# Pacing the GpSimd row scatters of the routing stage with a scratch fill

A Trainium2 kernel in raw Bass, reviewed for correctness before it was run.

## The reference

~~~python
import numpy as np
import jax
import jax.numpy as jnp
def _softmax(x, axis=-1):
    return jax.nn.softmax(x, axis=axis)
def _gelu(x):
    return jax.nn.gelu(x, approximate=True)
def _silu(x):
    return jax.nn.silu(x)
def _sigmoid(x):
    return jax.nn.sigmoid(x)
def _layernorm(x, axis=-1, eps=1e-05):
    m = jnp.mean(x, axis=axis, keepdims=True)
    v = jnp.var(x, axis=axis, keepdims=True)
    return (x - m) / jnp.sqrt(v + eps)
def _scatter_add(tgt, idx, src, axis=0):
    return tgt.at[idx].add(src)
def _segment_sum(src, seg, n):
    return jax.ops.segment_sum(src, seg, n)
kernel_name = 'mk_adaln_ffn_d2_seqx_r8_8a9123'
def setup_inputs(seed: int=0):
    np.random.seed(seed)
    _w = jnp.asarray
    def _rec_inputs():
        import jax
        import jax.numpy as jnp
        _rk = jax.random.key(seed)
        x = -7.109e-05 + 0.9999 * jax.random.normal(jax.random.fold_in(_rk, 1), (128, 32, 256), jnp.float32)
        _lenS = 32 - jax.random.randint(jax.random.fold_in(_rk, 7), (128,), 0, max(1, 32 // 4) + 1, jnp.int32)
        _lenS2 = 32 - jax.random.randint(jax.random.fold_in(_rk, 8), (128,), 0, max(1, 32 // 4) + 1, jnp.int32)
        itok_B_0_6 = jax.random.randint(jax.random.fold_in(_rk, 11), (128,), 0, 7, jnp.int32)
        itok_B_1_198 = jax.random.randint(jax.random.fold_in(_rk, 12), (128,), 1, 199, jnp.int32)
        return (x, itok_B_0_6, itok_B_1_198)
    x, itok_B_0_6, itok_B_1_198 = _rec_inputs()
    def _L0_cond_setup():
        import jax, jax.numpy as jnp
        import numpy as np
        B, T, D_IN, D_OUT = (16, 256, 256, 256)
        N_ADAPTERS, RANK = (8, 16)
        key = jax.random.key(seed)
        k_x, k_w, k_a, k_b, k_s, k_idx = jax.random.split(key, 6)
        x = jax.random.normal(k_x, (B, T, D_IN), dtype=jnp.float32)
        W = jax.random.normal(k_w, (D_OUT, D_IN), dtype=jnp.float32) * (1.0 / np.sqrt(D_IN))
        A = jax.random.normal(k_a, (N_ADAPTERS, RANK, D_IN), dtype=jnp.float32) * 0.02
        Bm = jax.random.normal(k_b, (N_ADAPTERS, D_OUT, RANK), dtype=jnp.float32) * 0.02
        scalings = jnp.ones((N_ADAPTERS,), dtype=jnp.float32)
        adapter_idx = jax.random.randint(k_idx, (B,), 0, N_ADAPTERS, dtype=jnp.int32)
        return {'x': x, 'W': W, 'A': A, 'Bm': Bm, 'scalings': scalings, 'adapter_idx': adapter_idx}
    _L0_cond_all = _L0_cond_setup()
    _L0_cond_in = {k: v for k, v in _L0_cond_all.items() if k in ('W', 'A', 'Bm', 'scalings')}
    del _L0_cond_all
    def _L0_ffn_setup():
        import jax, jax.numpy as jnp
        import numpy as np
        TOP_K = 2
        NUM_EXPERTS = 8
        ROUTE_SCALE = 1.0
        key = jax.random.key(seed)
        ks = jax.random.split(key, 8)
        bs, slen, dim, hidden, E = (4, 128, 256, 128, NUM_EXPERTS)
        s = 0.02
        return {'x': jax.random.normal(ks[0], (bs, slen, dim), jnp.float32), 'gate_w': jax.random.normal(ks[1], (E, dim), jnp.float32) * s, 'w1': jax.random.normal(ks[2], (E, hidden, dim), jnp.float32) * s, 'w2': jax.random.normal(ks[3], (E, dim, hidden), jnp.float32) * s, 'w3': jax.random.normal(ks[4], (E, hidden, dim), jnp.float32) * s, 'ws1': jax.random.normal(ks[5], (hidden, dim), jnp.float32) * s, 'ws2': jax.random.normal(ks[6], (dim, hidden), jnp.float32) * s, 'ws3': jax.random.normal(ks[7], (hidden, dim), jnp.float32) * s}
    _L0_ffn_all = _L0_ffn_setup()
    _L0_ffn_in = {k: v for k, v in _L0_ffn_all.items() if k in ('gate_w', 'w1', 'w2', 'w3', 'ws1', 'ws2', 'ws3')}
    del _L0_ffn_all
    def _L1_cond_setup():
        import jax, jax.numpy as jnp
        import numpy as np
        B, C, T = (128, 32, 256)
        S, D = (200, 32)
        key = jax.random.key(seed)
        k1, k2, k3 = jax.random.split(key, 3)
        x = jax.random.normal(k1, (B, C, T), dtype=jnp.float32)
        conditions = jax.random.randint(k2, (B,), 0, S, dtype=jnp.int64)
        weights = jax.random.normal(k3, (S, C, D), dtype=jnp.float32) / jnp.sqrt(jnp.float32(C))
        return {'x': x, 'conditions': conditions, 'weights': weights}
    _L1_cond_all = _L1_cond_setup()
    _L1_cond_in = {k: v for k, v in _L1_cond_all.items() if k in ('weights',)}
    del _L1_cond_all
    def _L1_ffn_setup():
        import jax, jax.numpy as jnp
        import numpy as np
        ACT_BITS = 8
        HIDDEN = 256
        INTERMEDIATE = 512
        EPS = 1e-05
        def fwht(x):
            shape = x.shape
            n = shape[-1]
            x = x.reshape(-1, n)
            h = 1
            while h < n:
                x = x.reshape(-1, n // (2 * h), 2, h)
                a, b = (x[:, :, 0, :], x[:, :, 1, :])
                x = jnp.stack((a + b, a - b), axis=2).reshape(-1, n)
                h *= 2
            return (x * (1.0 / np.sqrt(n))).reshape(shape)
        def _ste(x, q):
            return x + jax.lax.stop_gradient(q - x)
        def act_quant(x, bits):
            qb = float(2 ** (bits - 1) - 1)
            scale = qb / jnp.clip(jnp.max(jnp.abs(x), axis=-1, keepdims=True), EPS, None)
            q = jnp.clip(jnp.round(x * scale), -qb, qb) / scale
            return _ste(x, q)
        def weight_quant(w):
            scale = jnp.clip(jnp.mean(jnp.abs(w)), EPS, None)
            q = jnp.clip(jnp.round(w / scale), -1.0, 1.0) * scale
            return _ste(w, q)
        def hbitlinear(x, w, bits):
            xq = act_quant(fwht(x), bits)
            wq = weight_quant(w)
            return jnp.einsum('bsd,fd->bsf', xq, wq)
        key = jax.random.key(seed)
        k1, k2, k3 = jax.random.split(key, 3)
        hidden_states = jax.random.normal(k1, (4, 512, HIDDEN), dtype=jnp.float32)
        w_up = jax.random.normal(k2, (INTERMEDIATE, HIDDEN), dtype=jnp.float32) * 0.02
        w_down = jax.random.normal(k3, (HIDDEN, INTERMEDIATE), dtype=jnp.float32) * 0.02
        return {'hidden_states': hidden_states, 'w_up': w_up, 'w_down': w_down}
    _L1_ffn_all = _L1_ffn_setup()
    _L1_ffn_in = {k: v for k, v in _L1_ffn_all.items() if k in ('w_up', 'w_down')}
    del _L1_ffn_all
    return {'x': x, 'itok_B_0_6': itok_B_0_6, 'itok_B_1_198': itok_B_1_198, 'L0_cond_W': _L0_cond_in['W'], 'L0_cond_A': _L0_cond_in['A'], 'L0_cond_Bm': _L0_cond_in['Bm'], 'L0_cond_scalings': _L0_cond_in['scalings'], 'L0_ffn_gate_w': _L0_ffn_in['gate_w'], 'L0_ffn_w1': _L0_ffn_in['w1'], 'L0_ffn_w2': _L0_ffn_in['w2'], 'L0_ffn_w3': _L0_ffn_in['w3'], 'L0_ffn_ws1': _L0_ffn_in['ws1'], 'L0_ffn_ws2': _L0_ffn_in['ws2'], 'L0_ffn_ws3': _L0_ffn_in['ws3'], 'L1_cond_weights': _L1_cond_in['weights'], 'L1_ffn_w_up': _L1_ffn_in['w_up'], 'L1_ffn_w_down': _L1_ffn_in['w_down']}
def reference(x, itok_B_0_6, itok_B_1_198, L0_cond_W, L0_cond_A, L0_cond_Bm, L0_cond_scalings, L0_ffn_gate_w, L0_ffn_w1, L0_ffn_w2, L0_ffn_w3, L0_ffn_ws1, L0_ffn_ws2, L0_ffn_ws3, L1_cond_weights, L1_ffn_w_up, L1_ffn_w_down):
    import jax
    import jax.numpy as jnp
    def _L0_cond_ref(x, W, A, Bm, scalings, adapter_idx):
        import jax, jax.numpy as jnp
        import numpy as np
        B, T, D_IN, D_OUT = (16, 256, 256, 256)
        N_ADAPTERS, RANK = (8, 16)
        H = jnp.einsum('btd,od->bto', x, W)
        A_b = A[adapter_idx]
        B_b = Bm[adapter_idx]
        s_b = scalings[adapter_idx]
        xa = jnp.einsum('btd,brd->btr', x, A_b)
        delta = jnp.einsum('btr,bor->bto', xa, B_b)
        delta = jax.lax.stop_gradient(delta * s_b[:, None, None])
        return H + delta
    def _L0_ffn_ref(x, gate_w, w1, w2, w3, ws1, ws2, ws3):
        import jax, jax.numpy as jnp
        import numpy as np
        TOP_K = 2
        NUM_EXPERTS = 8
        ROUTE_SCALE = 1.0
        bs, slen, dim = x.shape
        xf = x.reshape(-1, dim)
        logits = (xf @ gate_w.T).astype(jnp.float32)
        scores = jax.nn.sigmoid(logits)
        top_scores, sel_idx = jax.lax.top_k(scores, TOP_K)
        top_scores = top_scores * ROUTE_SCALE
        routed = jnp.zeros_like(xf)
        for k in range(TOP_K):
            xs = xf * top_scores[:, k][:, None]
            h1 = jnp.einsum('td,ehd->teh', xs, w1)
            h3 = jnp.einsum('td,ehd->teh', xs, w3)
            h = jax.nn.silu(h1) * h3
            onehot = jax.nn.one_hot(sel_idx[:, k], NUM_EXPERTS, dtype=h.dtype)
            routed = routed + jnp.einsum('teh,te,edh->td', h, onehot, w2)
        shared = jax.nn.silu(xf @ ws1.T) * (xf @ ws3.T) @ ws2.T
        out = (shared + routed).reshape(bs, slen, dim)
        return out
    def _L1_cond_ref(x, conditions, weights):
        import jax, jax.numpy as jnp
        import numpy as np
        B, C, T = (128, 32, 256)
        S, D = (200, 32)
        w = weights[conditions]
        return jnp.einsum('bct,bcd->bdt', x, w)
    def _L1_ffn_ref(hidden_states, w_up, w_down):
        import jax, jax.numpy as jnp
        import numpy as np
        ACT_BITS = 8
        HIDDEN = 256
        INTERMEDIATE = 512
        EPS = 1e-05
        def fwht(x):
            shape = x.shape
            n = shape[-1]
            x = x.reshape(-1, n)
            h = 1
            while h < n:
                x = x.reshape(-1, n // (2 * h), 2, h)
                a, b = (x[:, :, 0, :], x[:, :, 1, :])
                x = jnp.stack((a + b, a - b), axis=2).reshape(-1, n)
                h *= 2
            return (x * (1.0 / np.sqrt(n))).reshape(shape)
        def _ste(x, q):
            return x + jax.lax.stop_gradient(q - x)
        def act_quant(x, bits):
            qb = float(2 ** (bits - 1) - 1)
            scale = qb / jnp.clip(jnp.max(jnp.abs(x), axis=-1, keepdims=True), EPS, None)
            q = jnp.clip(jnp.round(x * scale), -qb, qb) / scale
            return _ste(x, q)
        def weight_quant(w):
            scale = jnp.clip(jnp.mean(jnp.abs(w)), EPS, None)
            q = jnp.clip(jnp.round(w / scale), -1.0, 1.0) * scale
            return _ste(w, q)
        def hbitlinear(x, w, bits):
            xq = act_quant(fwht(x), bits)
            wq = weight_quant(w)
            return jnp.einsum('bsd,fd->bsf', xq, wq)
        h = hbitlinear(hidden_states, w_up, ACT_BITS)
        h = jnp.square(jax.nn.relu(h))
        return hbitlinear(h, w_down, ACT_BITS)
    x = x + _L0_ffn_ref(_L0_cond_ref(x, L0_cond_W, L0_cond_A, L0_cond_Bm, L0_cond_scalings, itok_B_0_6), L0_ffn_gate_w, L0_ffn_w1, L0_ffn_w2, L0_ffn_w3, L0_ffn_ws1, L0_ffn_ws2, L0_ffn_ws3)
    x = x + _L1_ffn_ref(_L1_cond_ref(x, itok_B_1_198, L1_cond_weights), L1_ffn_w_up, L1_ffn_w_down)
    return x
_drawn_inputs = setup_inputs
def setup_inputs(seed=0):
    import zlib
    import numpy as np
    out = dict(_drawn_inputs(seed))
    spreads = {'L0_cond_scalings': (1.0, 0.2)}
    factors = {}
    for name, (base, spread) in spreads.items():
        noise = np.random.default_rng([zlib.crc32(name.encode()), seed]).standard_normal(out[name].shape)
        drawn = base * np.exp(spread * noise) if base else spread * noise
        out[name] = jnp.asarray(drawn.astype(out[name].dtype))
    for name, factor in factors.items():
        out[name] = (out[name] * factor).astype(out[name].dtype)
    return out
~~~

## The kernel before

This version passed the check below.

Parts that the change does not touch are left out, as marked.

~~~python
from contextlib import ExitStack
import concourse.bass as bass
from concourse import mybir
F32 = mybir.dt.float32
F32R = mybir.dt.float32r
BF16 = mybir.dt.bfloat16
I32 = mybir.dt.int32
I8 = mybir.dt.int8
ALU = mybir.AluOpType
ACT = mybir.ActivationFunctionType
AX = mybir.AxisListType
P = 128
NT = 4096
TB = 512
NBLK = NT // TB
TPS = 16
PHASES = ((4, 25), (8, 46))
GROUP_SIZES = (2, 2, 2, 2)
SEGMENTS = (4, 8)
NPH = len(PHASES)
PARTS = len(SEGMENTS)
BIGGEST = max(SEGMENTS[0], SEGMENTS[1] - SEGMENTS[0])
ENDS = [b for b, _ in PHASES]
NE = 8
STILES = 47
TILES = [n for _, n in PHASES]
PAIRS = [(n + 1) // 2 for n in TILES]
FIRST_PAIR = [sum(PAIRS[:p]) for p in range(NPH + 1)]
ALL_PAIRS = sum(PAIRS)
TILES_OF = [min(2, n - 2 * i) for n in TILES for i in range((n + 1) // 2)]
CARRIED = [(8 * _e - sum(TILES[:-1]) + NE) // 2 for _e in SEGMENTS]
CARRIED[-1] = PAIRS[-1]
NSH = 2 * NBLK
NST = NSH + ALL_PAIRS
D = 256
HID = 512
MAGIC = 12582912.0
EPS = 1e-5
SAT = 17.4
QB = 127.0
C_G, C_R = 1024, 1808
PITCH = D + NE
C_W, C_A, C_B, C_S = 0, 2 * PITCH, 3 * PITCH, 4 * PITCH
C_V = C_S + 768
C_E = C_V + 256
EW = 768
C_END = C_E + NE * EW
TIME = {
# ... lines 49 to 237 left out
        297.7647, 298.2006, 310.4470, 310.8829, 318.4073, 318.8432, 324.1558, 324.5917, 325.0638, 325.4997],
    "relu": [
        205.2403, 205.7393, 215.7297, 217.3137, 226.7662, 230.3451, 236.6393, 237.1383, 256.9185, 258.5775, 262.0204,
        262.5453, 269.7334, 270.2324, 274.6279, 275.1269, 280.6369, 281.1359, 286.8469, 287.3459, 294.2962, 296.4617,
        299.1507, 299.6497, 311.6265, 312.1255, 319.2558, 319.7548, 324.8037, 325.3027, 325.8017, 328.8812],
    "square": [
        206.2383, 216.4997, 228.3686, 238.9257, 257.5675, 263.8583, 270.7314, 275.6259, 281.6349, 289.8749, 294.9452,
        302.0350, 313.7465, 321.1623, 326.3007, 329.3802],
    "square2": [
        206.7813, 217.9627, 232.9036, 239.4687, 259.2265, 263.3153, 272.0054, 276.1689, 282.1779, 288.7529, 297.4497,
        300.2987, 313.2035, 320.6193, 326.8437, 329.9232],
    "stage": [
        207.4743, 208.0843, 218.6557, 219.2657, 234.4374, 235.0474, 241.5887, 242.1987, 259.9195, 260.5295, 266.7895,
        267.3995, 273.0560, 273.6660, 276.9215, 277.5315, 284.6939, 285.3039, 292.7323, 293.3423, 298.6505, 299.2605,
        303.6305, 304.2405, 315.7530, 316.3630, 323.0321, 323.6421, 327.8681, 328.4781, 330.6162, 331.2262],
    "had2": [
        211.4492, 212.3372, 221.8867, 222.7747, 237.7982, 238.6862, 244.6497, 245.7617, 262.7595, 263.6475, 269.9573,
        270.8453, 276.1399, 278.0664, 280.8608, 281.7488, 289.3819, 292.6323, 298.6365, 299.5245, 301.5245, 303.2844,
        307.4085, 308.2965, 322.0301, 323.0478, 327.3651, 331.3602, 332.2482, 333.1362, 335.7652, 336.6532],
    "round2": [
        214.5717, 215.1507, 225.6082, 226.1872, 241.6361, 242.2151, 248.2797, 252.4022, 265.8820, 267.6425, 274.0489,
        277.9105, 283.2009, 284.1454, 284.8159, 289.2959, 297.9927, 298.5717, 302.9405, 303.5195, 311.0475, 312.6245,
        315.2915, 315.8705, 327.3867, 330.4662, 333.5947, 334.1737, 337.2152, 337.7942, 338.8877, 339.4667],
    "stats2": [
        212.6623, 223.7182, 238.8982, 246.4347, 264.1423, 271.4410, 281.4639, 283.0789, 294.6798, 301.2035, 308.9630,
        310.5780, 324.2476, 331.8317, 335.4782, 337.0932],
    "turn2": [
        228.3215, 237.5742, 245.5377, 255.3912, 271.7333, 289.1579, 295.1102, 300.4125, 304.1724, 309.4310, 320.9343,
        326.8075, 334.0242, 335.0677, 339.2850, 340.3607],
    "turn2_out": [
        228.9116, 238.0102, 245.9737, 255.8272, 273.1334, 290.4179, 295.5462, 300.8485, 304.6083, 310.1320, 321.7053,
        327.9657, 334.7527, 335.6682, 340.0457, 340.9612],
    "narrow": [
        232.2205, 239.5742, 254.1097, 257.0577, 282.6368, 291.6484, 296.7767, 302.4125, 312.4405, 321.1583, 325.9356,
        329.1962, 337.5412, 338.4131, 341.2762, 342.1917],
    "finish_scale": [
        217.8572, 237.6014, 250.0512, 255.9835, 276.7865, 281.3289, 288.7139, 303.4955, 308.4895, 314.4045, 318.1695,
        318.3045, 338.7657, 338.9007, 339.0357, 339.1707],
    "finish": [
        233.3044, 240.7987, 255.1935, 258.1415, 287.3184, 296.9003, 297.8605, 304.8460, 313.6145, 322.2421, 327.0781,
        334.6882, 339.3057, 340.0957, 342.3601, 343.2756],
    "store": [
        234.5126, 244.0571, 256.1055, 259.0535, 290.3241, 297.8123, 298.7725, 305.7580, 314.5265, 323.1541, 327.9901,
        335.6002, 340.2177, 341.0077, 343.2721, 344.1876],
    "y_half": [
        198.7819, 208.2533, 217.0427, 228.0976, 243.8971, 250.7087, 261.7494, 263.0443, 268.7704, 277.6395, 285.8839,
        288.4819, 301.7640, 305.5238, 314.6550, 318.6193],
    "y_fly": [
        199.2029, 199.5414, 208.6898, 209.0283, 217.5187, 217.9922, 228.5186, 228.8571, 244.3627, 244.7012, 251.1297,
        251.4682, 262.4725, 262.8110, 263.4653, 263.8038, 269.3425, 271.1025, 278.1370, 278.4755, 286.6414, 286.9799,
        289.1189, 289.4574, 302.8185, 303.1570, 308.1510, 308.6245, 315.0760, 315.4145, 319.0403, 319.3788],
    "stage2": [
        209.8063, 210.4163, 219.9932, 220.6032, 235.7749, 236.3849, 243.1472, 243.7572, 261.2570, 261.8670, 268.1270,
        268.7370, 274.5415, 275.1515, 278.8139, 279.6939, 286.0314, 288.1084, 294.0698, 296.2948, 299.9880, 300.5980,
        305.6360, 306.5160, 319.9873, 320.5973, 325.8626, 326.4726, 329.3536, 329.9636, 333.4727, 334.0827],
}
SET = [0, 1, 0, 1, 0, 1, 2, 3, 0, 1, 2, 3, 0, 1, 2, 3]
PAIRS_AFTER = (0, 0, 0, 0, 0, 4, 9, 0)
STEPS = []
for _b in range(NBLK):
    STEPS += [(True, 2 * _b), (True, 2 * _b + 1)]
    _n = sum(PAIRS_AFTER[:_b])
    STEPS += [(False, _n + _j) for _j in range(PAIRS_AFTER[_b] if _b < NBLK - 1 else ALL_PAIRS - _n)]
PLACE = {v: _i for _i, v in enumerate(STEPS)}
NX = 4
GROUPS = [(sum(GROUP_SIZES[:_i]), _n) for _i, _n in enumerate(GROUP_SIZES)]
NG = len(GROUPS)
GROUPS_OF = {_f + _n: _i + 1 for _i, (_f, _n) in enumerate(GROUPS)}
LAST_GROUP = [GROUPS_OF[_e] for _e in ENDS]
RING = 4
CAP = NT + P
WORD = 8
RAW = 5
XLATE = 4
WORDS = [(n + WORD - 1) // WORD for n in TILES]
W_MAX = max(WORDS)
WARM = 16
def adapter_moe_quant_ffn(nc, xT, x, adapter, cond, WA, WE, scal, cw, wuT, wdT, consts, consts16, out):
    with ExitStack() as ctx:
        def sb(name, shape, dt=F32):
            return ctx.enter_context(nc.sbuf_tensor(name, shape, dt))
        def pb(name):
            return ctx.enter_context(nc.psum_tensor(name, [P, 512], F32))
        def sem(name):
            return ctx.enter_context(nc.semaphore(name))
        gd = nc.dram_tensor("gd", (P, 1024), F32, kind="Internal").ap()
        hs = nc.dram_tensor("hs", (NE * CAP, PITCH), F32, kind="Internal").ap()
        ys = [nc.dram_tensor(f"ys{i}", (n * P, D), F32, kind="Internal").ap()
              for i, n in enumerate((TILES[0] + 2 * CARRIED[0], TILES[1]))]
        WH = sb("WH", [P, C_END], F32R)
        WL = sb("WL", [P, C_END], F32R)
        X1 = sb("X1", [P, 4 * NBLK, D])
        CON = sb("CON", [P, 313])
        IDENT, HADF = CON[:, 0:128], CON[:, 128:256]
        W8, EIDX, SLOT0 = CON[:, 256:264], CON[:, 264:265], CON[:, 265:265 + STILES]
        TILE0 = CON[:, 265:265 + WORD * W_MAX]
        OCTAL = sb("OCTAL", [P, W_MAX, WORD])
        C16 = sb("C16", [P, 3, P], BF16)
        LOWER, ONES16, IDB = C16[:, 0, :], C16[:, 1, :], C16[:, 2, :]
        ONES = sb("ONES", [P, P])
        IDXC = sb("IDXC", [P, 1], I32)
        SCAL = sb("SCAL", [P, 1])
        MASK = sb("MASK", [P, P])
        GS = sb("GS", [P, 11, P])
        XR1 = sb("XR1", [P, 2, TB])
        G4 = sb("G4", [P, 4, 16])
        MCB = sb("MCB", [P, P], BF16)
        SM = sb("SM", [P, 8, NE])
        PB = sb("PB", [P, PARTS + 1, 4, 2 * NE])
        LEN = sb("LEN", [P, PARTS + 1, NE])
        FILLED = sb("FILLED", [P, PARTS, NE + 1])
        START = sb("START", [P, PARTS + 1, NE])
        LINE = sb("LINE", [P, PARTS + 1, NE + 1])
        JUMP = sb("JUMP", [P, PARTS + 1, NE])
        OVER = sb("OVER", [P, max(WORD * W_MAX, 8 * BIGGEST) * NE])
        POSF = sb("POSF", [P, 2, 4 * NBLK])
        POS = sb("POS", [P, 2, 4 * NBLK], I32)
        BASE = sb("BASE", [P, NG + 1, NE])
        TAIL = sb("TAIL", [P, NE], I32)
        ZERO = sb("ZERO", [P, PITCH])
        SCOL = sb("SCOL", [P, 3, 2])
        EXF = sb("EXF", [P, 3 + PARTS, WORD * W_MAX])
        EX = sb("EX", [P, NPH, W_MAX], I32)
        ROWF = sb("ROWF", [P, 2 + PARTS, WORD * W_MAX])
        ROW = sb("ROW", [P, NPH, WORD * W_MAX], I32)
        POSY = sb("POSY", [P, 2, 4 * NBLK], I32)
        EDGE = sb("EDGE", [P, NE, 2])
        MOVE = sb("MOVE", [P, 1 + 2 * NE])
        STEP = sb("STEP", [P, 2 * NE])
        SUMS = sb("SUMS", [P, 2, 4 * BIGGEST])
        WU = sb("WU", [P, 2, HID], BF16)
        WD = sb("WD", [P, 4, D], BF16)
        SW = sb("SW", [P, 9])
        XIN = sb("XIN", [P, NX, 2, PITCH])
        YS = sb("YS", [P, 2, 2, D])
        XSH = sb("XSH", [P, 2, 2, 2 * P], F32R)
        XSL = sb("XSL", [P, 2, 2, 2 * P], F32R)
        T = sb("T", [P, 3, 2 * P])
        HH = sb("HH", [P, 3, 2 * P], F32R)
        HL = sb("HL", [P, 3, 2 * P], F32R)
        XFLAT = XIN[:, :, :, :].rearrange("p a b d -> p (a b d)")
        GATH = XFLAT[:, 2 * HID:4 * HID]
        WUR = XFLAT[:, 0:2 * HID].rearrange("p (k n) -> p k n", k=2)
        WDR = YS[:, :, :, :].rearrange("p a b d -> p (a b) d")
        RAWE = X1[:, 4 * XLATE:, :].rearrange("p t d -> p (t d)")[:, 0:RAW * EW].rearrange("p (e n) -> p e n", e=RAW)
        ZR = sb("ZR", [P, 6144], F32R)
        ZF = sb("ZF", [P, 6656])
        def zr(a, n):
            return ZR[:, a:a + n]
        def zf(a, n):
            return ZF[:, a:a + n]
        XH = zr(0, 2048).rearrange("p (a k t) -> p a k t", a=2, k=2)
        XL = zr(2048, 2048).rearrange("p (a k t) -> p a k t", a=2, k=2)
        XAH = zr(4096, 1024).rearrange("p (a t) -> p a t", a=2)
        XAL = zr(5120, 1024).rearrange("p (a t) -> p a t", a=2)
        HT = zf(0, 4 * RING * PITCH).rearrange("p (t d) -> p t d", d=PITCH)
        FOLDW = zf(4 * RING * PITCH, 512).rearrange("p (o d) -> p o d", o=2)
        FOLDB = zf(4 * RING * PITCH + 512, 256).rearrange("p (o d) -> p o d", o=2)
        RAWA, RAWB = zf(0, C_G), zf(C_G, C_R - C_G)
        XR = zf(5120, 1024).rearrange("p (k t) -> p k t", k=2)
        XR = [XR, XR1[:, :, :]]
        XA = zf(6144, 512)
        IDXI = XA[:, 0:P].bitcast(I32)
        def cut(v, c):
            return v.rearrange("p (c t) -> p c t", c=c)
        BD = zf(5120, 1024).rearrange("p (a t d) -> p a t d", a=2, t=4)
        SETS = [(cut(zf(1024 * i, 1024), 4), cut(zf(2048 + 1024 * i, 1024), 4),
                 cut(zf(6144 + 256 * i, 256).bitcast(BF16), 2), zf(4096 + 512 * i, 384).bitcast(I8),
                 sb(f"ST{i}", [P, 9, 2])) for i in range(2)]
        first2 = X1[:, 0:8, :].rearrange("p t d -> p (t d)")
        spare = [(first2[:, 0:1024], first2[:, 1024:2048]),
                 (YS[:, :, :, :].rearrange("p a b d -> p (a b d)"), GS[:, :, :].rearrange("p a b -> p (a b)")[:, 0:1024])]
        tiles = T[:, :, :].rearrange("p a n -> p (a n)")
        SETS += [(cut(spare[i][0], 4), cut(spare[i][1], 4),
                  cut(tiles[:, 256 * i:256 * i + 256].bitcast(BF16), 2),
                  XFLAT[:, 512 * i:512 * i + 384].bitcast(I8), sb(f"ST{2 + i}", [P, 9, 2])) for i in range(2)]
        UP = [pb(f"UP{i}") for i in range(2)]
        DN, LB, TR, HT2 = pb("DN"), pb("LB"), pb("TR"), pb("HT2")
        AUX = [pb(f"AUX{i}") for i in range(2)]
        names = ("con had c16 idc idi scl cg gw mag out wq "
                 "wh wl ft fc fo fh fl fw shh shl mask "
                 "xh xl xa xam xah xal h0w h0 hto glf gsil gch rank pl pt pos bs ext tl sco sct zr zs hom xt xth xtl "
                 "a sil t3 ht hh hl acc x1s ye bdz "
                 "y yh yb f st1 q1 q1t q1c up rl sq sq2 bf bf2 g st2 q2 q2t q2c dn fs fin "
                 "wsum wtot sw wt").split()
        S = {n: sem("s_" + n) for n in names}
        s_wa = [sem(f"s_wa{i}") for i in range(2)]
        s_we = [sem(f"s_we{i}") for i in range(NE)]
        s_x = [sem(f"p_x{i}") for i in range(NBLK)]
        s_bd = [sem(f"p_bd{i}") for i in range(2)]
        s_xi = [sem(f"p_xi{i}") for i in range(NX)]
        s_xr = [sem(f"p_xr{i}") for i in range(2)]
        s_st = [sem(f"p_st{i}") for i in range(RING)]
        s_y = [sem(f"p_y{i}") for i in range(2)]
        s_g = [[sem(f"p_g{k}{i}") for i in range(4)] for k in range(2)]
        s_o = [sem(f"p_o{i}") for i in range(2 * NBLK)]
        plan = {e: [] for e in ("sync", "gpsimd", "scalar", "vector", "tensor")}
        def put(engine, t, fn):
            plan[engine].append((t, len(plan[engine]), fn))
        used, when = {}, {}
        def at(engine, name, key, fn, i=0):
            k = used.get(name, 0)
            used[name] = k + 1
            t = when[(name, key, i)] = TIME[name][k]
            put(engine, t, fn)
        EARLY = -1000
        def load_first(e):
            e.dma_start(RAWA, WA[:, 0:C_G]).then_inc(s_wa[0], 16)
            e.dma_start(XR[0], xT.rearrange("(k p) t -> p k t", p=P)[:, :, 0:TB]).then_inc(s_xr[0], 16)
            e.dma_start(RAWB, WA[:, C_G:C_R]).then_inc(s_wa[1], 16)
            e.dma_start(IDXI, adapter.partition_broadcast(P)).then_inc(S["idi"], 16)
        put("sync", EARLY, load_first)
        def load_small(e):
            e.dma_start(CON[:, 0:P], consts[:, 0:P]).then_inc(S["con"], 16)
            e.dma_start(CON[:, 2 * P:313], consts[:, 2 * P:313]).then_inc(S["con"], 16)
            e.dma_start(IDXC[:, :], cond.rearrange("(p a) -> p a", a=1)).then_inc(S["idc"], 16)
            e.dma_start(SCAL[:, :], scal).then_inc(S["scl"], 16)
            e.wait_ge(S["mag"], 4)
            e.activation(ZERO[:, 0:1], ZERO[:, 0:1], ACT.Silu).then_inc(S["zs"], 1)
        put("scalar", EARLY, load_small)
        def load_later(e):
            e.wait_ge(S["xl"], 2)
            e.dma_start(C16[:, :, :], consts16).then_inc(S["c16"], 16)
            e.dma_start(CON[:, P:2 * P], consts[:, P:2 * P]).then_inc(S["had"], 16)
        at("sync", "load_later", 0, load_later)
        def load_expert(e, i):
            if i >= RAW:
                e.wait_ge(S["wl"], 2 + i - RAW + 1)
            e.dma_start(RAWE[:, i % RAW, :], WE[i]).then_inc(s_we[i], 16)
        for i in range(NE):
            at("sync", "load_expert", 0, lambda e, i=i: load_expert(e, i))
        def load_wq(e):
            e.wait_ge(S["xl"], 4)
            e.dma_start(WUR, wuT.rearrange("(p b) n -> p b n", b=2)).then_inc(S["wq"], 16)
            for c in range(2):
                e.dma_start(WDR[:, 2 * c:2 * c + 2, :],
                            wdT[c * 2 * P:(c + 1) * 2 * P, :].rearrange("(p b) n -> p b n", b=2)).then_inc(S["wq"], 16)
        at("sync", "load_wq", 0, load_wq)
        def gather(e):
            e.memset(ONES[:, :], 1.0).then_inc(S["mag"], 1)
            e.memset(PB[:, :, :, :], 0.0)
# ... lines 479 to 783 left out
                    e.tensor_tensor(HL[:, s % 3, :], T[:, s % 3, :], HH[:, s % 3, :].bitcast(F32), ALU.subtract)\
                     .then_inc(S["hl"], 1)
                def s_down(e, s=s):
                    e.wait_ge(S["hl"], s + 1)
                    if b == 0:
                        e.wait_ge(S["wl"], 2)
                    down_free(e, s)
                    for c in range(2):
                        for n, (hh, w) in enumerate(((HH, WH), (HL, WH), (HH, WL))):
                            mm = e.matmul(DN[:, c * D:(c + 1) * D], hh[:, s % 3, c * P:(c + 1) * P],
                                          w[:, C_V:C_E], start=(n == 0), stop=(n == 2))
                    mm.then_inc(S["acc"], 1)
                def s_out(e, s=s, m=m, h=h):
                    e.wait_ge(S["acc"], s + 1)
                    if h == 0:
                        e.wait_ge(s_x[b], 16)
                    v = X1[:, 2 * m:2 * m + 2, :].rearrange("p t d -> p (t d)")
                    e.tensor_tensor(v, DN[:, :], v, ALU.add).then_inc(S["x1s"], 1)
                at("tensor", "s_up", b, s_up, h)
                at("scalar", "s_silu", b, s_silu, h)
                at("vector", "s_times3", b, s_times3, h)
                at("scalar", "s_h_hi", b, s_h_hi, h)
                at("vector", "s_h_lo", b, s_h_lo, h)
                at("tensor", "s_down", b, s_down, h)
                at("vector", "s_out", b, s_out, h)
        def plan_route(g):
            b0, blocks = GROUPS[g]
            GT = 4 * blocks
            t0 = 4 * b0
            half = 8 * (g % 2)
            cols = slice(NE * half, NE * (half + GT))
            tiles = slice(t0, t0 + GT)
            slot = 4 * (b0 % RING)
            n = [18 * g]
            def link(e, ins):
                n[0] += 1
                ins.then_inc(S["gch"], 1)
                e.wait_ge(S["gch"], n[0])
            def f(i):
                return GS[:, i, cols]
            def r(i):
                return f(i).rearrange("p (t e) -> p t e", e=NE)
            def g4(i):
                return G4[:, i, half:half + GT]
            def c(i):
                return g4(i).unsqueeze(2).broadcast_to([P, GT, NE])
            def nonzero(e):
                e.wait_ge(S["glf"], b0 + blocks)
                link(e, e.tensor_scalar(f(0), f(2), 0.0, 1e-30, ALU.is_equal, ALU.mult))
                link(e, e.tensor_tensor(f(1), f(2), f(0), ALU.add))
            at("vector", "nonzero", g, nonzero)
            def gate_silu(e):
                e.wait_ge(S["gch"], 18 * g + 2)
                e.activation(f(2), f(1), ACT.Silu).then_inc(S["gsil"], 1)
            at("scalar", "gate_silu", g, gate_silu)
            w8 = W8.unsqueeze(1).broadcast_to([P, GT, NE])
            def sigmoid(e):
                link(e, e.reciprocal(f(4), f(1)))
                e.wait_ge(S["gsil"], g + 1)
                link(e, e.tensor_tensor(f(5), f(2), f(4), ALU.mult))
                link(e, e.tensor_scalar(f(6), f(1), SAT, None, ALU.is_ge))
                link(e, e.scalar_tensor_tensor(out=f(3), in0=f(5), scalar=1.0, in1=f(6), op0=ALU.min, op1=ALU.max))
            at("vector", "sigmoid", g, sigmoid)
            def pick(e, j, sc, base):
                link(e, e.tensor_reduce(g4(2 * j), r(sc), AX.X, ALU.max))
                link(e, e.tensor_tensor(r(base), r(sc), c(2 * j), ALU.is_equal))
                link(e, e.tensor_tensor(r(base + 1), r(base), w8, ALU.mult))
                link(e, e.tensor_reduce(g4(2 * j + 1), r(base + 1), AX.X, ALU.max))
                link(e, e.tensor_tensor(r(base + 2), r(base + 1), c(2 * j + 1), ALU.is_equal))
                if j == 0:
                    link(e, e.scalar_tensor_tensor(out=f(7), in0=f(6), scalar=-4.0, in1=f(3), op0=ALU.mult, op1=ALU.add))
                else:
                    link(e, e.tensor_tensor(MCB[:, cols], f(6), f(10), ALU.add))
            at("vector", "top1", g, lambda e: pick(e, 0, 3, 4))
            at("vector", "top2", g, lambda e: pick(e, 1, 7, 8))
            def scores(e):
                e.wait_ge(S["gch"], 18 * g + 6)
                e.tensor_copy(HT[:, slot:slot + GT, D:PITCH], r(3)).then_inc(S["sco"], 1)
            at("vector", "scores", g, scores)
            def rank(e):
                e.wait_ge(S["gch"], 18 * g + 18)
                if g == 0:
                    e.wait_ge(S["c16"], 16)
                bank_free(e, "LB", ("rank", g, 0))
                m, w = MCB[:, cols], GT * NE
                e.matmul(LB[:, 0:w], LOWER, m, start=True, stop=False, skip_group_check=True)
                for t in range(GT):
                    mt = m[:, t * NE:(t + 1) * NE]
                    mm = e.matmul(LB[:, w:w + NE], ONES16, mt, start=False, stop=(t == GT - 1), skip_group_check=True)
                    if t < GT - 1:
                        k = GT - 1 - t
                        e.matmul(LB[:, (t + 1) * NE:w].rearrange("p (t e) -> p t e", e=NE), ONES16,
                                 mt.unsqueeze(1).broadcast_to([P, k, NE]), start=False, stop=(t == GT - 2),
                                 skip_group_check=True)
                mm.then_inc(S["rank"], 1)
            at("tensor", "rank", g, rank)
            filled = BASE[:, g, :]
            def place(e):
                k = [6 * g]
                def link(ins):
                    k[0] += 1
                    ins.then_inc(S["pl"], 1)
                    e.wait_ge(S["pl"], k[0])
                e.wait_ge(S["rank"], g + 1)
                if g == 0:
                    e.wait_ge(S["bs"], 1)
                w = GT * NE
                link(e.tensor_tensor(r(0), LB[:, 0:w].rearrange("p (t e) -> p t e", e=NE),
                                     filled.unsqueeze(1).broadcast_to([P, GT, NE]), ALU.add))
                link(e.tensor_tensor(BASE[:, g + 1, :], LB[:, w:w + NE], filled, ALU.add))
                for j, m in ((0, 6), (1, 10)):
                    link(e.tensor_tensor(r(4 + j), r(0), r(m), ALU.mult))
                    link(e.tensor_reduce(POSF[:, j, tiles], r(4 + j), AX.X, ALU.add))
                e.tensor_copy(POS[:, :, tiles], POSF[:, :, tiles]).then_inc(S["pos"], 1)
            at("vector", "place", g, place)
            def scatter(e, t, k):
                b = b0 + t // 4
                if t == 0 and k == 0:
                    e.wait_ge(S["pos"], g + 1)
                    e.wait_ge(S["sco"], g + 1)
                e.indirect_dma_start(hs, bass.IndirectOffsetOnAxis(ap=POS[:, k, t0 + t:t0 + t + 1], axis=0),
                                     HT[:, slot + t, :], None).then_inc(s_st[b % RING], 16)
            for t in range(GT):
                for k in range(2):
                    at("gpsimd", "scatter", g, lambda e, t=t, k=k: scatter(e, t, k), 2 * t + k)
        links = [0]
        def link(e, ins):
            links[0] += 1
            ins.then_inc(S["pt"], 1)
            e.wait_ge(S["pt"], links[0])
        def whole(e, out, rows, bias):
            link(e, e.tensor_scalar(SM[:, 4, :], rows, bias, 1.0 / P, ALU.add, ALU.mult))
            link(e, e.tensor_scalar(SM[:, 5, :], SM[:, 4, :], MAGIC, None, ALU.add))
            link(e, e.tensor_scalar(out, SM[:, 5, :], MAGIC, float(P), ALU.subtract, ALU.mult))
        def running(e, length, k):
            link(e, e.tensor_copy(PB[:, k, 0, NE:2 * NE], length))
            for i, d in enumerate((1, 2, 4)):
                link(e, e.tensor_tensor(PB[:, k, i + 1, NE:2 * NE], PB[:, k, i, NE:2 * NE], PB[:, k, i, NE - d:2 * NE - d],
                                        ALU.add))
        def spread(e, k, n, filled, jump):
            over = OVER[:, 0:n * NE].rearrange("p (i e) -> p i e", e=NE)
            link(e, e.tensor_tensor(over, filled.unsqueeze(1).broadcast_to([P, n, NE]),
                                    TILE0[:, 0:n].unsqueeze(2).broadcast_to([P, n, NE]), ALU.is_le))
            link(e, e.tensor_reduce(EXF[:, k, 0:n], over, AX.X, ALU.add))
            link(e, e.tensor_tensor(over, over, jump.unsqueeze(1).broadcast_to([P, n, NE]), ALU.mult))
            link(e, e.tensor_reduce(ROWF[:, k, 0:n], over, AX.X, ALU.add))
        def tables(e, p, n, number, rows, line):
            words = n // WORD
            link(e, e.scalar_tensor_tensor(out=EXF[:, PARTS + 1, 0:n], in0=number, scalar=float(NE - 1),
                                           in1=OCTAL[:, 0:words, :].rearrange("p w j -> p (w j)"), op0=ALU.min, op1=ALU.mult))
            link(e, e.tensor_reduce(EXF[:, PARTS + 2, 0:words], EXF[:, PARTS + 1, 0:n].rearrange("p (w j) -> p w j", j=WORD), AX.X, ALU.add))
            e.tensor_copy(EX[:, p, 0:words], EXF[:, PARTS + 2, 0:words]).then_inc(S["ext"], 1)
            link(e, e.scalar_tensor_tensor(out=ROWF[:, PARTS + 1, 0:n], in0=rows, scalar=line, in1=TILE0[:, 0:n],
                                           op0=ALU.add, op1=ALU.add))
            e.tensor_scalar(ROW[:, p, 0:n], ROWF[:, PARTS + 1, 0:n], BASE[:, LAST_GROUP[p], NE - 1:NE], None, ALU.min)\
             .then_inc(S["ext"], 1)
        ORIGIN = BASE[:, 0, :]
        def plan_first():
            n = WORD * WORDS[0]
            length, filled = LEN[:, PARTS, :], PB[:, PARTS, 3, :]
            line, jump = LINE[:, PARTS, :], JUMP[:, PARTS, :]
            def first_count(e):
                e.wait_ge(S["pl"], 6 * LAST_GROUP[0])
                e.wait_ge(S["mag"], 3)
                link(e, e.tensor_tensor(SM[:, 0, :], BASE[:, LAST_GROUP[0], :], ORIGIN, ALU.subtract))
                whole(e, length, SM[:, 0, :], -63.5)
                running(e, length, PARTS)
                link(e, e.tensor_tensor(line[:, 0:NE], ORIGIN, filled[:, NE - 1:2 * NE - 1], ALU.subtract))
                link(e, e.tensor_tensor(jump[:, 0:NE - 1], line[:, 1:NE], line[:, 0:NE - 1], ALU.subtract))
            at("vector", "first_count", 0, first_count)
            def first_tables(e):
                spread(e, PARTS, n, filled[:, NE:2 * NE], jump)
                tables(e, 0, n, EXF[:, PARTS, 0:n], ROWF[:, PARTS, 0:n], line[:, 0:1])
            at("vector", "first_tables", 0, first_tables)
            def first_done(e):
                link(e, e.tensor_scalar(SM[:, 1, :], filled[:, NE - 1:2 * NE - 1], -1.0, float(P * TILES[0]), ALU.mult, ALU.add))
                link(e, e.scalar_tensor_tensor(out=SM[:, 2, :], in0=SM[:, 1, :], scalar=0.0, in1=length, op0=ALU.max, op1=ALU.min))
                link(e, e.tensor_tensor(START[:, 0, :], SM[:, 2, :], ORIGIN, ALU.add))
            at("vector", "first_done", 0, first_done)
        def plan_homes(p):
            lo, hi = 4 * (SEGMENTS[p - 1] if p else 0), 4 * SEGMENTS[p]
            n = hi - lo
            def home(e):
                pieces = ((ORIGIN, LINE[:, PARTS, 0:NE], 0), (START[:, 0, :], LINE[:, 0, 0:NE], P * TILES[0]),
                          (START[:, 1, :], LINE[:, 1, 0:NE], 0))
                if p:
                    pieces = ((START[:, 0, :], LINE[:, 0, 0:NE], 0), pieces[2])
                else:
                    pieces = pieces[0:2]
                for i, (start, line, slot) in enumerate(pieces):
                    link(e, e.tensor_copy(EDGE[:, :, i], start))
                    link(e, e.tensor_scalar(MOVE[:, 1:1 + 2 * NE].rearrange("p (e i) -> p e i", i=2)[:, :, i], line, -1.0, float(slot), ALU.mult, ALU.add))
                link(e, e.tensor_tensor(STEP[:, :], MOVE[:, 1:1 + 2 * NE], MOVE[:, 0:2 * NE], ALU.subtract))
                edge = EDGE[:, :, :].rearrange("p e i -> p (e i)").unsqueeze(1).broadcast_to([P, n, 2 * NE])
                step = STEP[:, :].unsqueeze(1).broadcast_to([P, n, 2 * NE])
                over = OVER[:, 0:2 * NE * n].rearrange("p (t i) -> p t i", i=2 * NE)
                for k in range(2):
                    link(e, e.tensor_tensor(over, edge, POSF[:, k, lo:hi].unsqueeze(2).broadcast_to([P, n, 2 * NE]), ALU.is_le))
                    link(e, e.tensor_tensor(over, over, step, ALU.mult))
                    link(e, e.tensor_reduce(SUMS[:, k, 0:n], over, AX.X, ALU.add))
                e.tensor_tensor(POSY[:, :, lo:hi], POSF[:, :, lo:hi], SUMS[:, :, 0:n], ALU.add).then_inc(S["hom"], 1)
            at("vector", "home", p, home)
        def plan_segment(c):
            n = WORD * WORDS[1]
            length, filled, line, jump = LEN[:, c, :], FILLED[:, c, :], LINE[:, c, :], JUMP[:, c, :]
            end = BASE[:, GROUPS_OF[SEGMENTS[c]], :]
            def count(e):
                e.wait_ge(S["pl"], 6 * GROUPS_OF[SEGMENTS[c]])
                if c == PARTS - 1:
                    e.tensor_copy(TAIL[:, :], end).then_inc(S["tl"], 1)
                link(e, e.tensor_tensor(SM[:, 0, :], end, START[:, c, :], ALU.subtract))
                whole(e, length, SM[:, 0, :], 63.5)
                link(e, e.tensor_tensor(START[:, c + 1, :], START[:, c, :], length, ALU.add))
                running(e, length, c)
                total = PB[:, c, 3, NE - 1:2 * NE]
                if c == 0:
                    link(e, e.tensor_copy(filled, total))
                else:
                    link(e, e.tensor_scalar(filled, total, FILLED[:, c - 1, NE:NE + 1], None, ALU.add))
            at("vector", "count", c, count)
            def jumps(e):
                link(e, e.tensor_tensor(line[:, 0:NE], START[:, c, :], filled[:, 0:NE], ALU.subtract))
                link(e, e.tensor_tensor(line[:, NE:NE + 1], START[:, c + 1, 0:1], filled[:, NE:NE + 1], ALU.subtract))
                w = NE if c < PARTS - 1 else NE - 1
                link(e, e.tensor_tensor(jump[:, 0:w], line[:, 1:w + 1], line[:, 0:w], ALU.subtract))
                spread(e, c, n, filled[:, 1:NE + 1], jump)
            at("vector", "jumps", c, jumps)
            def last_tables(e):
                number, rows, part, digit = EXF[:, 0, 0:n], ROWF[:, 0, 0:n], EXF[:, PARTS + 1, 0:n], EXF[:, PARTS + 2, 0:n]
                for k in range(1, PARTS):
                    link(e, e.tensor_scalar(part, EXF[:, k - 1, 0:n], float(NE), -float(NE), ALU.is_ge, ALU.mult))
                    link(e, e.tensor_tensor(digit, part, EXF[:, k, 0:n], ALU.add))
                    link(e, e.tensor_tensor(number, number, digit, ALU.add))
                    link(e, e.tensor_tensor(rows, rows, ROWF[:, k, 0:n], ALU.add))
                tables(e, 1, n, number, rows, LINE[:, 0, 0:1])
            if c == PARTS - 1:
                at("vector", "last_tables", 0, last_tables)
            def tails(e):
                e.wait_ge(S["tl"], 1)
                e.wait_ge(S["mag"], 4)
                e.wait_ge(S["zs"], 1)
# ... lines 1025 to 1492 left out
        BANKS = [((AUX[0], "AUX0"), (LB, "LB")), ((AUX[1], "AUX1"), (LB, "LB")),
                 ((UP[0], "UP0"), (TR, "TR")), ((UP[1], "UP1"), (HT2, "HT2"))]
        FROM_STEPS = {"UP0": ("t3", NST), "UP1": ("t3", NST), "TR": ("xtl", ALL_PAIRS), "HT2": ("hl", NST)}
# ... lines 1496 to 1554 left out
def kernel(x, itok_B_0_6, itok_B_1_198, L0_cond_W, L0_cond_A, L0_cond_Bm, L0_cond_scalings, L0_ffn_gate_w,
# ... lines 1556 to 1599 left out
    for name, a in ins:
        a = np.ascontiguousarray(a)
        arrays["in_" + name] = a
        args.append(nc.dram_tensor("in_" + name, a.shape, mb.dt.from_np(a.dtype), kind="ExternalInput").ap())
    out = nc.dram_tensor("out_0", (4096, 256), mb.dt.float32, kind="ExternalOutput").ap()
# ... lines 1605 to 1608 left out
~~~

## The change

Each routing group sends its token rows, with scores appended, to the expert-ordered DRAM buffer `hs` through indirect DMAs issued from GpSimd, two per 128-token tile. The change spaces these scatters out: before each one GpSimd fills a private 256-column scratch tile `PACE` with zeros, which takes a short, fixed time. The DMAs should then reach the shared DMA engines less densely, leaving room for other transfers. The data path, the semaphores and the order of work on each engine stay as they were.

~~~diff
--- before.py
+++ after.py
@@ -354,8 +354,9 @@
         POS = sb("POS", [P, 2, 4 * NBLK], I32)
         BASE = sb("BASE", [P, NG + 1, NE])
         TAIL = sb("TAIL", [P, NE], I32)
         ZERO = sb("ZERO", [P, PITCH])
+        PACE = sb("PACE", [P, 256])
         SCOL = sb("SCOL", [P, 3, 2])
         EXF = sb("EXF", [P, 3 + PARTS, WORD * W_MAX])
         EX = sb("EX", [P, NPH, W_MAX], I32)
         ROWF = sb("ROWF", [P, 2 + PARTS, WORD * W_MAX])
@@ -900,8 +901,9 @@
                 b = b0 + t // 4
                 if t == 0 and k == 0:
                     e.wait_ge(S["pos"], g + 1)
                     e.wait_ge(S["sco"], g + 1)
+                e.memset(PACE[:, :], 0.0)
                 e.indirect_dma_start(hs, bass.IndirectOffsetOnAxis(ap=POS[:, k, t0 + t:t0 + t + 1], axis=0),
                                      HT[:, slot + t, :], None).then_inc(s_st[b % RING], 16)
             for t in range(GT):
                 for k in range(2):
~~~

## The check

The check is the build for the chip, then a run in the instruction-level simulator with its race detector on. The run must end, and the outputs must be finite and agree with the reference within bounds. The ways it can end:

A. it passes
B. a data race: two accesses to the same memory (SBUF, PSUM or DRAM) that nothing orders, a PSUM bank conflict among them
C. a semaphore race: a wait that different increments can meet, or an increment or clear that is not ordered with a wait and can change what the wait sees
D. deadlock or hang: instructions wait on each other for ever, whether the build finds the cycle, the simulator stops, or the run times out
E. NaN or inf turns up in an output or on the way
F. wrong values: finite, but they differ from the reference by more than the check allows
G. a read of memory that was never written or still holds another tile's data, or an access out of bounds
H. the build refuses the kernel: no space, an operand or instruction that the hardware rules do not allow, or a check of the builder such as low-precision accumulation
I. the chip stops the program with an error

## The review, before the run

**What the change touches.** It adds one SBUF tensor, `PACE`, of [128, 256] fp32. It adds one GpSimd instruction, `e.memset(PACE[:, :], 0.0)`, before every `indirect_dma_start` in `scatter`. With four groups, `GT` = 8 and two choices per tile, that makes 64 memsets.

**Ordering of `PACE`, the place that deserves the least trust.** The only accesses are those 64 writes, all from GpSimd. No instruction shown reads `PACE`, and it aliases nothing. The memset has no `then_inc`, and inside a group no wait stands between one memset and the next. A detector that demands a semaphore for every same-engine overlap would report write after write here.

Against that, all 64 writes have the same address, partitions and value. The Trainium skill (GPSIMD Engine Reference) gives each Q7 core its own 16 partitions and warns about a Pool instruction that reads partitions another core wrote. Here the same core rewrites the same bytes and nothing reads them.

The passing version also leans on Pool order. `e.memset(PB[:, :, :, :], 0.0)` shows no increment of its own on its line, while `first_count` relies on the `mag` count before using `PB`. That suggests later Pool increments cover earlier Pool writes, though the lines after it are not shown. The doubt is small but not closed.

**Space.** Per-partition bytes, summed from the shown `sb` calls:
- `WH` and `WL` take 2 × 8224 × 4 = 65,792, and `X1` takes 32,768.
- `ZR` takes 24,576 and `ZF` takes 26,624.
- `XIN` takes 8,448. `YS`, `XSH`, `XSL` and `XR1` take 4,096 each.
- `T`, `HH` and `HL` take 3,072 each, and `GS` takes 5,632.
- With the small tables, weights and `ST0` to `ST3`, the total is about 205,200.

`PACE` adds 1,024, giving about 206,200. The Trainium skill (SBUF — State Buffer) puts the usable space at about 208 KiB, or 212,992 bytes. About 6.8 KB remains, enough for alignment padding. Only further allocations in the omitted lines could overturn this.

**Address shift.** Tensors allocated after `ZERO` may move by 1,024 bytes, which preserves element alignment and the bitcasts. All views are derived from their own tensor, so aliasing is unchanged.

**Semaphores.** Each scatter still gives `then_inc(s_st[b % RING], 16)`, and the memset increments nothing. Waits on `pos` and `sco` still occur once per group at `t == 0 and k == 0`, before the memset. No count changes.

**Deadlock.** The memset waits on nothing. It sits in the same closure as the DMA, so the `TIME` order of closures on GpSimd is unchanged. No new edge between engines exists, so no new cycle can form.

**Scatter sources and offsets.** `POS` and `HT[:, slot + t, :]` are still read after the `pos` and `sco` waits. Scatters run later, so reuse of `HT` slots by the group two later and reads of `hs` depend on `s_st`. Those waits are in omitted lines, but they are semaphore waits in a version that passed with the detector on. The added time does not weaken them.

**Operand legality.** The memset is fp32, SBUF, full 128 partitions and unit step. It has the same form as `e.memset(ONES[:, :], 1.0)` on the same engine. PSUM is not involved.

**Uninitialised reads and numerics.** `PACE` is written only. No arithmetic, dtype or index changes, so finite wrong values or NaN have no path.

**Cost.** 256 elements at about one cycle each at 1.2 GHz is roughly 0.2 µs plus dispatch per scatter. Over 64 scatters this is tens of microseconds at most on GpSimd, too little to run out of time. Contention with VectorE on the shared port only stalls.

Chances: A 74%, B 15%, C 2%, D 1%, E 0.5%, F 1%, G 0.5%, H 5%, I 1%.

Forecast: A.

## The result

The version failed with a data race.

~~~text
RaceCondition: Single-core race (core 0)
WRITE(PACE) without proper synchronization with prior op WRITE(PACE) which is Pool instruction #19, but this WRITE is only synchronized with Pool instructions through #17.
Prior Instruction I-937 :  PL Memset wait:S[s_sco]>=1 out=[dt.float32@PACE_set:[[256, 128], [1, 256]]] mode=Const constant=0 
Current Instruction I-941 :  PL Memset out=[dt.float32@PACE_set:[[256, 128], [1, 256]]] mode=Const constant=0 
~~~

## The repair

A later version passed the same check. Against the failing version:

~~~diff
--- before.py
+++ after.py
@@ -412,19 +412,19 @@
         SETS += [(cut(spare[i][0], 4), cut(spare[i][1], 4),
                   cut(tiles[:, 256 * i:256 * i + 256].bitcast(BF16), 2),
                   XFLAT[:, 512 * i:512 * i + 384].bitcast(I8), sb(f"ST{2 + i}", [P, 9, 2])) for i in range(2)]
         UP = [pb(f"UP{i}") for i in range(2)]
         DN, LB, TR, HT2 = pb("DN"), pb("LB"), pb("TR"), pb("HT2")
         AUX = [pb(f"AUX{i}") for i in range(2)]
         names = ("con had c16 idc idi scl cg gw mag out wq "
                  "wh wl ft fc fo fh fl fw shh shl mask "
                  "xh xl xa xam xah xal h0w h0 hto glf gsil gch rank pl pt pos bs ext tl sco sct zr zs hom xt xth xtl "
-                 "a sil t3 ht hh hl acc x1s ye bdz "
+                 "pac a sil t3 ht hh hl acc x1s ye bdz "
                  "y yh yb f st1 q1 q1t q1c up rl sq sq2 bf bf2 g st2 q2 q2t q2c dn fs fin "
                  "wsum wtot sw wt").split()
         S = {n: sem("s_" + n) for n in names}
         s_wa = [sem(f"s_wa{i}") for i in range(2)]
         s_we = [sem(f"s_we{i}") for i in range(NE)]
         s_x = [sem(f"p_x{i}") for i in range(NBLK)]
         s_bd = [sem(f"p_bd{i}") for i in range(2)]
         s_xi = [sem(f"p_xi{i}") for i in range(NX)]
         s_xr = [sem(f"p_xr{i}") for i in range(2)]
@@ -896,19 +896,22 @@
                     link(e.tensor_tensor(r(4 + j), r(0), r(m), ALU.mult))
                     link(e.tensor_reduce(POSF[:, j, tiles], r(4 + j), AX.X, ALU.add))
                 e.tensor_copy(POS[:, :, tiles], POSF[:, :, tiles]).then_inc(S["pos"], 1)
             at("vector", "place", g, place)
             def scatter(e, t, k):
                 b = b0 + t // 4
                 if t == 0 and k == 0:
                     e.wait_ge(S["pos"], g + 1)
                     e.wait_ge(S["sco"], g + 1)
-                e.memset(PACE[:, :], 0.0)
+                k_th = 2 * t0 + 2 * t + k
+                if k_th > 0:
+                    e.wait_ge(S["pac"], k_th)
+                e.memset(PACE[:, :], 0.0).then_inc(S["pac"], 1)
                 e.indirect_dma_start(hs, bass.IndirectOffsetOnAxis(ap=POS[:, k, t0 + t:t0 + t + 1], axis=0),
                                      HT[:, slot + t, :], None).then_inc(s_st[b % RING], 16)
             for t in range(GT):
                 for k in range(2):
                     at("gpsimd", "scatter", g, lambda e, t=t, k=k: scatter(e, t, k), 2 * t + k)
         links = [0]
         def link(e, ins):
             links[0] += 1
             ins.then_inc(S["pt"], 1)
~~~

## Which parts matter

Each of these was run through the same check:

- only the part of the repair at lines 421 to 421 (from `"a sil t3 ht hh hl acc x1s ye bdz "`) of the failing version: failed with a data race, as before

## Why

**The fault.** The cause is one line in `scatter`, run before each of 64 scatters:

`e.memset(PACE[:, :], 0.0)`

All 64 memsets write the same tile, `PACE`. The memset carries no `then_inc`. `scatter` puts no wait between it and the next memset unless a new group begins.

**How the message arises.**
- The prior instruction shows `wait:S[s_sco]>=1`. The code waits `e.wait_ge(S["sco"], g + 1)` only at `t == 0 and k == 0`, so this is the memset of group 0, tile 0, choice 0.
- The next memset on GpSimd belongs to tile 0, choice 1. The repaired version confirms that order: with the schedule unchanged, it could only finish if the memsets run in the order of `k_th`.
- That second memset has no wait of its own, as the printed current instruction shows. Between the two stands the `indirect_dma_start`. Its `then_inc(s_st[b % RING], 16)` marks the end of a DMA, and `scatter` does not wait for it.
- The first memset is Pool instruction #19. GpSimd has observed completion only through #17. The second write overlaps #19 with nothing ordering the two, so the detector stops there.

In this run the detector gave no credit for issue order on GpSimd. It also takes no account of both writes storing the same zeros.

The `pos` and `sco` waits do not help. They wait for increments by the Vector engine, and they come before the first memset of a group, not between memsets inside it. In `scatter` as printed, the other neighbouring pairs inside a group have the same shape.

**The repair.** Two lines carry the order:

`e.wait_ge(S["pac"], k_th)` and `e.memset(PACE[:, :], 0.0).then_inc(S["pac"], 1)`

`k_th = 2 * t0 + 2 * t + k` numbers the memsets across groups. `t0` is 0, 8, 16 and 24, and each group has 16 memsets, so `k_th` runs from 0 to 63. Memset number `k_th` waits for exactly `k_th` increments, which means every earlier memset has completed. The first has nothing to wait for, hence `if k_th > 0`. This is a real completion edge and cures the ordering fault. It changes no value, since every write stores zero and no printed line reads `PACE`.

The added name `pac` only creates the semaphore. Run alone it failed with the same race, so it orders nothing. The `scatter` lines need it because `S` is built from `names`. Those lines without it would find no key `pac` (not run).

**What is not settled.** What Pool #17 and #18 are, and which wait covers #17, is not shown. The `scatter` lines were not run apart from the name. Whether alternating between tiles would also pass was not run.

## On a chip

Probably only the checker objects: every racing write stores zero in the same bytes and no printed line reads `PACE`, so no order of the writes changes a result. The Trainium skill (GPSIMD Engine Reference) says consecutive Pool instructions are no barrier between cores, but also that each core serves its own 16 partitions, so each byte here is rewritten by one core. No chip run is shown.

## The review in hindsight

The review found the place and the mechanism. It called `PACE` the place that deserves the least trust and wrote that a strict detector "would report write after write here". It then gave B 15% and chose A.

The step that went wrong is resting the forecast on "Here the same core rewrites the same bytes and nothing reads them." That argues that the race is harmless, while the check asks whether something orders the two writes.

The support drawn from `e.memset(PB[:, :, :, :], 0.0)` was also weak. A later increment can cover an earlier write only for work that comes after a wait on it. Inside a group `scatter` puts no wait between two `PACE` memsets, and the reported second one carries none, so that reading could not save it even if true.

The printed code pointed the other way. `place` links its Vector instructions with `ins.then_inc(S["pl"], 1)` followed by `e.wait_ge(S["pl"], k[0])`. `home` does the same through `pt` when it rewrites `OVER` for the second `k`. These closures order overlapping Vector work by semaphore, and the new memset has neither half of that pattern.

The checks of space, counts and deadlock met no contradiction in the run.

## What to carry to other kernels

When an instruction is added that writes a scratch tile repeatedly, look for the completion edge between each write and the next, even on one engine (other than TensorE within one row tile, whose matmuls complete in program order) and even if nobody reads the tile. This detector reported two same-engine writes of the same constant. Waits at the start of a group do not order the writes inside it, and declaring a semaphore orders nothing until an increment and a wait use it. Judge harmlessness of a race separately from whether the check will report it.
